# A change to a kernel

A Trainium2 kernel in raw Bass. Each change is traced through the code before it is run; then its result is given, and at the end why.

## The inputs

From the reference program:

~~~python
kernel_name = 'mk_cond_resid_d2_seqx_r8_0d1b16'
~~~

The reference program's inputs, by name, type and shape:

~~~text
x: float32 [8, 128, 512]
itok_Bx16_0_63: int32 [8, 16]
itok_B_207_1644: int32 [8]
itok_B_0_7: int32 [8]
L0_cond_Wq: float32 [4096, 512]
L0_cond_Wk: float32 [1024, 512]
L0_cond_Wv: float32 [1024, 512]
L0_cond_Wo: float32 [512, 4096]
L0_cond_q_norm_w: float32 [128]
L0_cond_k_norm_w: float32 [128]
L0_cond_k_cache: float32 [64, 32, 8, 128]
L0_cond_v_cache: float32 [64, 32, 8, 128]
L1_cond_W: float32 [512, 512]
L1_cond_Wr: float32 [8, 512]
L1_cond_A: float32 [8, 16, 512]
L1_cond_B: float32 [8, 512, 16]
~~~

## The kernel

This version passes the check below. Parts that the changes do not touch are left out, as marked.

~~~python
from contextlib import ExitStack
import numpy as np
import concourse.bass as bass
from concourse import mybir
F32 = mybir.dt.float32
F32R = mybir.dt.float32r
BF16 = mybir.dt.bfloat16
I32 = mybir.dt.int32
U32 = mybir.dt.uint32
ALU = mybir.AluOpType
ACT = mybir.ActivationFunctionType
AX_X = mybir.AxisListType.X
P = 128
B = 8
S = 128
HID = 512
D = 128
HALF = D // 2
HK = 8
REP = 4
HQ = HK * REP
PAGES, PSIZE, NPP = 64, 32, 16
L = PSIZE * NPP
KEYS = L + S
# ... lines 25 to 27 left out
KC = HID // P
QW = REP * D
WW = QW + 2 * D
NH = REP + 1
G = HK * B
# ... lines 33 to 38 stand in the diff
LANG_BIAS = 5.0
LORA_SCALING = 32.0 / 16.0
THETA = 10000.0
C_INVF = 0
C_IDENT = C_INVF + HALF
C_EXPERT = C_IDENT + P
C_ROW = C_EXPERT + E
C_SLOT = C_ROW + 1
C_END = C_SLOT + 1
I_BLOCK = 0
I_LEN = I_BLOCK + B * CT
I_LANG = I_LEN + B
I_END = I_LANG + B
TWO_PI = 2.0 * np.pi
TWO_PI_A = 6.28125
TWO_PI_B = float(np.float32(int((TWO_PI - TWO_PI_A) * 2**20) / 2**20))
TWO_PI_C = float(np.float32(TWO_PI - TWO_PI_A - TWO_PI_B))
PI_BELOW = 3.1415925
UNITS = ["O", "T0", "Q", "T1", "Y", "T2", "QT", "KTC", "KV", "KTN", "T3", "TN"]
NU = len(UNITS)
NBANK = 4
TURN_X = {(6, "Q"): 0, (6, "KV"): 1, (7, "Q"): 2, (7, "QT"): 3, (7, "KTC"): 4, (7, "KTN"): 5, (7, "KV"): 6}
def attention_lora(nc, xT, x, wqkv, wo, kv, normw, kpos, consts, ints, w1, wB, out):
    with ExitStack() as ctx:
        def sb(name, shape, dt=F32):
            return ctx.enter_context(nc.sbuf_tensor(name, shape, dt))
        def sem(name):
            return ctx.enter_context(nc.semaphore(name))
        xt_hi, xt_lo = sb("xt_hi", [P, KC, B * S], F32R), sb("xt_lo", [P, KC, B * S], F32R)
        w_raw = sb("w_raw", [P, KC * WW])
        w_hi, w_lo = sb("w_hi", [P, KC * WW], F32R), sb("w_lo", [P, KC * WW], F32R)
        wo_raw = sb("wo_raw", [P, REP * HID])
        wo_hi, wo_lo = sb("wo_hi", [P, REP * HID], F32R), sb("wo_lo", [P, REP * HID], F32R)
        kv_raw = sb("kv_raw", [P, 2, CT, 2 * D])
        y = sb("y", [P, B, HID])
        mask = sb("mask", [P, B, KEYS], BF16)
        cos = sb("cos", [P, B, HALF])
        sin = sb("sin", [P, B, D])
        cst = sb("cst", [P, C_END])
        cin = sb("cin", [P, I_END], I32)
        nw = sb("nw", [P, NH, D])
        raw = sb("raw", [P, 2, WW])
        wr = sb("wr", [P, NH, D])
        u = sb("u", [P, NH, D])
        rot = sb("rot", [P, NH, D])
        m2 = sb("m2", [P, NH, D])
        qt_hi, qt_lo = sb("qt_hi", [P, QW], F32R), sb("qt_lo", [P, QW], F32R)
        kt_hi, kt_lo = sb("kt_hi", [P, KEYS], F32R), sb("kt_lo", [P, KEYS], F32R)
# ... lines 87 to 93 stand in the diff
        recip = sb("recip", [P, 2, REP])
# ... lines 95 to 97 left out
        mhalf = sb("mhalf", [P, NH])
        pos = sb("pos", [P, B])
# ... lines 100 to 105 stand in the diff
        logits = sb("logits", [P, B, E])
        top = sb("top", [P, B, 8])
        topi = sb("topi", [P, B, 8], U32)
        topf = sb("topf", [P, B, 2])
        gd = sb("gd", [P, B])
        ge = sb("ge", [P, B])
        gs = sb("gs", [P, B])
        gw = sb("gw", [P, 2, B])
        gate = sb("gate", [P, 2, B, E])
        ident = cst[:, C_IDENT:C_IDENT + P]
        wh = w_hi[:].rearrange("p (k n) -> p k n", k=KC)
        wl = w_lo[:].rearrange("p (k n) -> p k n", k=KC)
        wrw = w_raw[:].rearrange("p (k n) -> p k n", k=KC)
# ... lines 119 to 140 stand in the diff
        def has(i, off):
            return not isinstance(i, int) or 0 <= i + off < G
        def wait(eng, s, i, off, per=1, nth=None):
            add = off * per + (per if nth is None else nth)
            if isinstance(i, int):
                if i + off >= 0:
                    eng.wait_ge(s, i * per + add)
            else:
                eng.wait_ge(s, (i if per == 1 else i * per) + add)
# ... lines 150 to 154 left out
        def bank(unit):
            return ps_w[:, UNITS.index(unit) % NBANK, :]
# ... lines 157 to 162 stand in the diff
            n = UNITS.index(unit)
            while True:
                n -= NBANK
                if n < 0:
                    n, b = n + NU, b - 1
                if b < -2:
                    return
                s, per, nth, off = FREES[UNITS[n]]
                if turned(i, b, UNITS[n]) is not None:
                    pe.wait_ge(d_xlo, B + turned(i, b, UNITS[n]) + 1)
                    return
                if has(i, b + off):
                    wait(pe, s, i, b + off, per, nth)
                    return
# ... lines 177 to 183 stand in the diff
            for k, (a_hi, a_lo, b_hi, b_lo) in enumerate(pairs):
                if before is not None:
                    before(k)
                nc.tensor.matmul(out_ap, a_hi, b_hi, start=start and k == 0, stop=False)
# ... lines 188 to 213 stand in the diff
                sp.wait_ge(d_wolo, h * 4)
                sp.dma_start(wo_raw[:], wo[h]).then_inc(s_woraw, 16)
            with sp.Fori(1, HK) as h:
                next_weights(h)
            sp.wait_ge(d_wlo, HK * SPLITS)
            sp.dma_start(w_raw[:, 0:KC * WL], w1[:, :]).then_inc(s_wraw, 16)
            sp.wait_ge(d_wolo, HK * 4)
# ... lines 221 to 229 stand in the diff
            def gather(b):
                pool.wait_ge(d_rows, 1)
                nc.gpsimd.tensor_scalar(rows[:, b % B, :], rows[:, b % B, :], float(PAGES * PSIZE), None,
                                        ALU.add).then_inc(p_rows, 1)
# ... lines 234 to 283 left out
                gather_dma(0, b)
# ... lines 285 to 291 stand in the diff
            with pool.Fori(B, G - B, B) as i:
# ... lines 293 to 297 left out
        def _(act):
            def split_w(k0, k1, c0, c1):
                nc.scalar.activation(wh[:, k0:k1, c0:c1], wrw[:, k0:k1, c0:c1], ACT.Copy).then_inc(a_whi, 1)
            def split_wo(h):
# ... lines 302 to 310 stand in the diff
                    act.wait_ge(pe_xt, c + 1)
                    nc.scalar.activation(xt_hi[:, :, c * S:(c + 1) * S], bank(unit).rearrange("p (k s) -> p k s", k=KC),
                                         ACT.Copy).then_inc(a_xhi, 1)
            def step(i, b):
# ... lines 315 to 323 left out
                def probs(h):
                    wait(act, pe_t, i, b, 4, h + 1)
                    nc.scalar.activation(pt_hi[:, 0:CT, h, :], bank(f"T{h}").rearrange("p (t q) -> p t q", t=CT),
                                         ACT.Copy).then_inc(a_pt, 1)
                def query_weights(k):
                    if has(i, B):
                        if k == 0:
# ... lines 331 to 336 stand in the diff
                        act.wait_ge(s_woraw, i * 2 + 16)
# ... lines 338 to 351 left out
                if has(i, b):
                    exps(0)
                    norm(0)
                    exps(1)
# ... lines 356 to 365 stand in the diff
                    norm(2)
                if b == 1:
                    output_weights(2)
# ... lines 369 to 374 stand in the diff
                    output_weights(3)
                if b == B - 3:
                    query_weights(0)
                if b == B - 2 and has(i, B):
# ... lines 379 to 389 stand in the diff
                    norm(3)
                if b == 0:
# ... lines 392 to 402 stand in the diff
                    wait(act, pe_qt, i, g1)
                    nc.scalar.activation(qt_hi[:], bank("QT"), ACT.Copy).then_inc(a_qt, 1)
# ... lines 405 to 410 left out
                if has(i, b):
# ... lines 412 to 418 stand in the diff
                act.wait_ge(s_w0[k], 16)
                split_w(k, k + 1, 0, QW)
            split_w(0, KC // 2, QW, WW)
            split_w(KC // 2, KC, QW, WW)
            act.wait_ge(d_ang, 1)
            ang = ps[:, 0, 0:B * HALF].rearrange("p (b d) -> p b d", b=B)
# ... lines 425 to 430 stand in the diff
                for b in range(B):
# ... lines 432 to 456 stand in the diff
                return nc.vector.tensor_tensor(out_ap, full, hi.bitcast(F32), ALU.subtract)
            def split_w(k0, k1, c0, c1):
                low(wl[:, k0:k1, c0:c1], wrw[:, k0:k1, c0:c1], wh[:, k0:k1, c0:c1]).then_inc(d_wlo, 1)
            def split_wo(i, h):
                dve.wait_ge(a_wohi, (i >> 1) + (h + 1))
# ... lines 462 to 471 stand in the diff
                    dve.wait_ge(a_xhi, B + c + 1)
                    low(xt_lo[:, :, c * S:(c + 1) * S], bank(unit).rearrange("p (k s) -> p k s", k=KC),
                        xt_hi[:, :, c * S:(c + 1) * S]).then_inc(d_xlo, 1)
            def step(i, b):
# ... lines 476 to 494 left out
                def query_weights(k):
                    if has(i, B):
                        dve.wait_ge(a_whi, next_split(i, k))
                        split_w(k, k + 1, 0, QW)
                def key_value_weights(c):
# ... lines 500 to 505 stand in the diff
                    over_sum(0)
                if has(i, g1):
# ... lines 508 to 513 stand in the diff
                    query_weights(2)
                if has(i, b):
# ... lines 516 to 524 stand in the diff
                    wait(dve, p_wr, i, g1)
                    wait(dve, d_ss, i, g1)
# ... lines 527 to 530 left out
                if has(i, g1):
                    wait(dve, d_u, i, g1)
# ... lines 533 to 538 stand in the diff
                    split_wo(i, 2)
# ... lines 540 to 543 left out
                if b == B - 3:
                    query_weights(0)
                if b == B - 2:
# ... lines 547 to 558 stand in the diff
                    nc.vector.tensor_tensor(yb, bank("Y"), yb, ALU.add).then_inc(d_y, 1)
                if b == 0:
# ... lines 561 to 571 stand in the diff
                    wait(dve, a_qt, i, g1)
                    low(qt_lo[:], bank("QT"), qt_hi[:]).then_inc(d_qt, 1)
# ... lines 574 to 585 left out
            def tab(ins):
                ins.then_inc(d_gate, 1)
                n_tab[0] += 1
                dve.wait_ge(d_gate, n_tab[0])
# ... lines 590 to 601 left out
            tab(nc.vector.tensor_tensor(ang, cst[:, C_INVF:C_INVF + HALF].unsqueeze(1).to_broadcast([P, B, HALF]),
# ... lines 603 to 689 stand in the diff
                c = turned(i, b, unit)
# ... lines 691 to 693 left out
                wait_bank(pe, i, b, unit)
# ... lines 695 to 700 stand in the diff
                def scores(h):
# ... lines 702 to 710 left out
                    for n, (a, c) in enumerate(((qh, kt_hi), (qh, kt_lo), (ql, kt_hi))):
                        for half in range(2):
# ... lines 713 to 718 stand in the diff
                    for t in range(CT):
                        last = nc.tensor.transpose(bank(f"T{h}")[:, t * S:(t + 1) * S], ps[:, h, t * P:(t + 1) * P], ident)
                    last.then_inc(pe_t, 1)
# ... lines 722 to 727 stand in the diff
                    wait_bank(pe, i, b, "O")
                    three_passes(bank("O"), [(v_hi[:, t, :], v_lo[:, t, :],
# ... lines 730 to 735 stand in the diff
                if has(i, g2):
                    if isinstance(i, int) and i == 0:
                        pe.wait_ge(d_xlo, min(g2, B - 1) + 1)
# ... lines 739 to 761 left out
                if has(i, g1):
# ... lines 763 to 769 left out
                    for t in range(CT):
                        last = nc.tensor.transpose(bank("KTC")[:, t * P:(t + 1) * P], kv_raw[:, g1 % 2, t, 0:D], ident)
# ... lines 772 to 777 stand in the diff
                    if g2 == B:
                        pe.wait_ge(d_wlo, next_split(i, SPLITS - 1))
                    wait_bank(pe, i, b, "KV")
# ... lines 781 to 789 stand in the diff
                    wait_bank(pe, i, b, "TN")
                    for h in range(REP):
                        last = nc.tensor.transpose(bank("TN")[:, h * S:(h + 1) * S], ps[:, h, L:KEYS], ident)
# ... lines 793 to 797 left out
            with pe.Fori(B, G - B, B) as i:
                for b in range(B):
# ... lines 800 to 850 stand in the diff
    from concourse.bass_utils import run_bass_kernel_spmd as _run
# ... lines 852 to 856 left out
    xT = x.transpose(2, 0, 1).reshape(KC, P, 2, B * S // 2).transpose(2, 1, 0, 3).reshape(2, P, -1)
# ... lines 858 to 871 left out
    kpos = np.empty((P, KEYS), np.float32)
# ... lines 873 to 888 left out
~~~

## The check

Each version is built for the chip and then run in the instruction-level simulator with its race detector on. The run must end, and the outputs must be finite and agree with the reference within bounds. A version can fail by a data race, a semaphore race, a deadlock, NaN or inf, wrong values, a read of memory that it has not written, or a refusal by the build. The simulator fills memory that was never written with NaN and refuses most reads of bytes that still belong to an earlier tile.

## Change 1, to the kernel above

~~~diff
--- before.py
+++ after.py
@@ -33,6 +33,8 @@
 E, R = 8, 16
 ER = E * R
 WL = HID + ER + E
+WLH = WL // 2
+HB = B // 2
 SCALE = 1.0 / float(np.sqrt(D))
 NORM_EPS = 1e-6
 MASKED = -1e30
@@ -87,7 +89,6 @@
         v_hi, v_lo = sb("v_hi", [P, KT, D], F32R), sb("v_lo", [P, KT, D], F32R)
         ps = sb("ps", [P, REP, KEYS])
         pt_hi, pt_lo = sb("pt_hi", [P, KT, REP, S], F32R), sb("pt_lo", [P, KT, REP, S], F32R)
-        res = sb("res", [P, 2, HID])
         o_hi, o_lo = sb("o_hi", [P, REP * S], F32R), sb("o_lo", [P, REP * S], F32R)
         negmax = sb("negmax", [P, 2, REP])
         rowsum = sb("rowsum", [P, 2, REP])
@@ -100,6 +101,7 @@
         lenf = sb("lenf", [P, B])
         langf = sb("langf", [P, B])
         halfpi = sb("halfpi", [P, 1])
+        unused = sb("unused", [P, 1])
         blkf = sb("blkf", [P, B, CT])
         rows = sb("rows", [P, B, CT], I32)
         lang_bias = sb("lang_bias", [P, B, E])
@@ -119,22 +121,23 @@
         ps_s = ctx.enter_context(nc.psum_tensor("ps_s", [P, 2, 2, 512], F32))
         ps_w = ctx.enter_context(nc.psum_tensor("ps_w", [P, NBANK, 512], F32))
         s_ints, s_cst, s_tables = sem("ints_landed"), sem("consts_landed"), sem("norms_and_key_numbers_landed")
-        s_x0, s_x1, s_y, s_out = sem("x0_landed"), sem("x1_landed"), sem("y_landed"), [sem("out_stored0"), sem("out_stored1")]
+        s_xt = [sem(f"x_transposed{n}_landed") for n in range(3)]
+        s_y, s_out = [sem("x_first_half_landed"), sem("x_second_half_landed")], sem("out_stored")
         s_w0 = [sem(f"first_wqkv{k}_landed") for k in range(KC)]
         s_wraw, s_woraw = sem("wqkv_landed"), sem("wo_landed")
         s_kv = [sem("kv0_landed"), sem("kv1_landed")]
         pe_q, pe_kv, pe_qt, pe_ktc, pe_ktn = sem("pe_q"), sem("pe_kv"), sem("pe_qt"), sem("pe_ktc"), sem("pe_ktn")
         pe_s, pe_t, pe_tn, pe_o, pe_y = sem("pe_s"), sem("pe_t"), sem("pe_tn"), sem("pe_o"), sem("pe_y")
-        pe_xt, pe_ar, pe_ht, pe_out = sem("pe_xt"), sem("pe_ar"), sem("pe_ht"), sem("pe_out")
+        pe_xt, pe_base, pe_ar, pe_ht, pe_out = sem("pe_xt"), sem("pe_base"), sem("pe_ar"), sem("pe_ht"), sem("pe_out")
         a_xhi, a_whi, a_wohi = sem("a_xhi"), sem("a_whi"), sem("a_wohi")
         a_sincos, a_exp, a_q, a_kv, a_sq = sem("a_sincos"), sem("a_exp"), sem("a_q"), sem("a_kv"), sem("a_sq")
         a_qt, a_ktc, a_ktn, a_pt, a_norm, a_o = sem("a_qt"), sem("a_ktc"), sem("a_ktn"), sem("a_pt"), sem("a_norm"), sem("a_o")
-        a_h, a_ge, a_ht = sem("a_h"), sem("a_ge"), sem("a_ht")
+        a_table, a_h, a_ge, a_ht = sem("a_table"), sem("a_h"), sem("a_ge"), sem("a_ht")
         d_tab, d_xlo, d_wlo, d_wolo, d_rows = sem("d_tab"), sem("d_xlo"), sem("d_wlo"), sem("d_wolo"), sem("d_rows")
-        d_mask, d_ang, d_ss, d_u, d_m2 = sem("d_mask"), sem("d_ang"), sem("d_ss"), sem("d_u"), sem("d_m2")
+        d_mask, d_bias, d_ang, d_ss, d_u, d_m2 = sem("d_mask"), sem("d_bias"), sem("d_ang"), sem("d_ss"), sem("d_u"), sem("d_m2")
         d_qt, d_ktc, d_ktn, d_max, d_pt = sem("d_qt"), sem("d_ktc"), sem("d_ktn"), sem("d_max"), sem("d_pt")
         d_recip, d_olo, d_y = sem("d_recip"), sem("d_olo"), sem("d_y")
-        d_gate, d_lg, d_gd, d_hg, d_ht, d_fin = sem("d_gate"), sem("d_lg"), sem("d_gd"), sem("d_hg"), sem("d_ht"), sem("d_fin")
+        d_base, d_gate, d_lg, d_gd, d_hg, d_ht, d_fin = sem("d_base"), sem("d_gate"), sem("d_lg"), sem("d_gd"), sem("d_hg"), sem("d_ht"), sem("d_fin")
         d_mark, p_mark = sem("d_mark"), sem("p_mark")
         p_init, p_ms, p_rstd, p_wr, p_m1, p_rot = sem("p_init"), sem("p_ms"), sem("p_rstd"), sem("p_wr"), sem("p_m1"), sem("p_rot")
         p_vhi, p_v, p_rows = sem("p_vhi"), sem("p_v"), sem("p_rows")
@@ -157,6 +160,10 @@
         FREES = {"O": (d_olo, 1, 1, -1), "T0": (d_pt, 5, 1, 0), "Q": (a_q, 1, 1, 2), "T1": (d_pt, 5, 2, 0),
                  "QT": (d_qt, 1, 1, 1), "KTC": (d_ktc, 1, 1, 1), "KTN": (d_ktn, 1, 1, 1), "Y": (d_y, 1, 1, -1),
                  "T2": (d_pt, 5, 3, 0), "KV": (a_kv, 1, 1, 2), "T3": (d_pt, 5, 4, 0), "TN": (d_pt, 5, 5, 0)}
+        def first_steps_x(i, b):
+            if not isinstance(i, int) or i > 0 or b < -1 or b > 3:
+                return ()
+            return (2, 3) if b < 0 else (b + 4,)
         def turned(i, b, unit):
             return TURN_X.get((b, unit)) if isinstance(i, int) and i == G - B else None
         def wait_bank(pe, i, b, unit):
@@ -177,7 +184,6 @@
         def next_split(i, k):
             return (i >> 3) * SPLITS + (SPLITS + k + 1)
         SPLITS = KC + 2
-        LAST_TURN = 3
         def three_passes(out_ap, pairs, start=True, stop=True, before=None):
             n = len(pairs)
             last = None
@@ -188,26 +194,41 @@
                 nc.tensor.matmul(out_ap, a_hi, b_lo, start=False, stop=False)
                 last = nc.tensor.matmul(out_ap, a_lo, b_hi, start=False, stop=stop and k == n - 1)
             return last
+        def last_step(i, b):
+            return isinstance(i, int) and i == G - B and b == B
+        def base_banks(b):
+            if b == B - 1:
+                return [(ps_s[:, 1, 0, :], slice(0, HID))]
+            return [(ps_s[:, b % 2, 0, 0:WLH], slice(0, WLH)), (ps_s[:, b % 2, 1, 0:HID - WLH], slice(WLH, HID))]
         def expert_bank(b):
-            return ps_s[:, b % 2, b // 2 % 2, 0:ER + E]
+            return ps_s[:, b % 2, 1, HID - WLH:WLH]
         def result_bank(b):
-            n = b % 6
-            return ps_w[:, 2 + n, :] if n < 2 else ps_s[:, n % 2, (n - 2) // 2, :]
+            return ps_w[:, 2 + b % 2, :] if b < HB + 2 else ps_s[:, 0, b % 2, :]
+        kpos_stage = raw[:, 1, 0:KEYS]
+        def xt_stage(half, c0, c1):
+            return y[:, half * HB:(half + 1) * HB, :].rearrange("p b h -> p (b h)").rearrange(
+                "p (k n) -> p k n", k=KC)[:, :, c0 * S:c1 * S]
         hflat = ps[:].rearrange("p h k -> p (h k)")
         block = ctx.enter_context(nc.Block())
         @block.sync
         def _(sp):
+            def x_transposed(n, half, c0, c1):
+                sp.dma_start(xt_stage(half, c0, c1), xT[half].rearrange("p (k n) -> p k n", k=KC)[:, :, c0 * S:c1 * S]
+                             ).then_inc(s_xt[n], 16)
             sp.dma_start(cin[:], ints[:, :]).then_inc(s_ints, 16)
             sp.dma_start(cst[:], consts[:, :]).then_inc(s_cst, 16)
-            sp.dma_start(y[:, 0:B // 2, :].rearrange("p b h -> p (b h)"), xT[0]).then_inc(s_x0, 16)
+            x_transposed(0, 0, 0, 2)
             for k in range(KC):
                 sp.dma_start(wrw[:, k, :], wqkv[0].rearrange("p (k n) -> p k n", k=KC)[:, k, :]).then_inc(s_w0[k], 16)
+            sp.dma_start(kpos_stage, kpos[:, :]).then_inc(s_tables, 16)
             sp.dma_start(nw[:].rearrange("p h d -> p (h d)"), normw[:, :]).then_inc(s_tables, 16)
-            sp.dma_start(rot[:].rearrange("p h d -> p (h d)"), kpos[:, :]).then_inc(s_tables, 16)
-            sp.dma_start(y[:, B // 2:B, :].rearrange("p b h -> p (b h)"), xT[1]).then_inc(s_x1, 16)
+            x_transposed(1, 0, 2, 4)
+            x_transposed(2, 1, 0, 4)
             sp.dma_start(wo_raw[:], wo[0]).then_inc(s_woraw, 16)
-            sp.wait_ge(d_xlo, B)
-            sp.dma_start(y[:], x.rearrange("b s h -> s b h")).then_inc(s_y, 16)
+            for half in range(2):
+                sp.wait_ge(d_xlo, (half + 1) * HB)
+                sp.dma_start(y[:, half * HB:(half + 1) * HB, :], x[half * HB:(half + 1) * HB].rearrange("b s h -> s b h")
+                             ).then_inc(s_y[half], 16)
             def next_weights(h):
                 sp.wait_ge(d_wlo, h * SPLITS)
                 sp.dma_start(w_raw[:], wqkv[h]).then_inc(s_wraw, 16)
@@ -221,9 +242,8 @@
             sp.dma_start(wo_raw[:, 0:HID], wB[:, :]).then_inc(s_woraw, 16)
             for b in range(B):
                 sp.wait_ge(d_fin, b + 1)
-                sp.dma_start(out[b], res[:, b % 2, :]).then_inc(s_out[b % 2], 16)
-            for stored in s_out:
-                sp.wait_ge(stored, 16 * B // 2)
+                sp.dma_start(out[b], y[:, b, :]).then_inc(s_out, 16)
+            sp.wait_ge(s_out, 16 * B)
         @block.gpsimd
         def _(pool):
             nc.gpsimd.memset(mhalf[:], -0.5).then_inc(p_init, 1)
@@ -285,7 +305,6 @@
             pool.wait_ge(s_tables, 32)
             pool.wait_ge(a_sincos, 2)
             pool.wait_ge(d_tab, 1)
-            pool.wait_ge(d_mask, B)
             pool.wait_ge(p_init, 1)
             for b in range(-2, B):
                 step(0, b)
@@ -302,9 +321,14 @@
                 c = slice(h * HID, (h + 1) * HID)
                 nc.scalar.activation(wo_hi[:, c], wo_raw[:, c], ACT.Copy).then_inc(a_wohi, 1)
             def split_x(b):
-                half, c = b // (B // 2), b % (B // 2)
-                src = y[:, half * (B // 2):(half + 1) * (B // 2), :].rearrange("p b h -> p (b h)").rearrange("p (k n) -> p k n", k=KC)
-                nc.scalar.activation(xt_hi[:, :, b * S:(b + 1) * S], src[:, :, c * S:(c + 1) * S], ACT.Copy).then_inc(a_xhi, 1)
+                half, c = b // HB, b % HB
+                if b == 0 or b == 2 or b == HB:
+                    act.wait_ge(s_xt[(b > 0) + (b > 2)], 16)
+                nc.scalar.activation(xt_hi[:, :, b * S:(b + 1) * S], xt_stage(half, c, c + 1), ACT.Copy).then_inc(a_xhi, 1)
+            def expert_products(b):
+                act.wait_ge(pe_ar, b + 1)
+                act.wait_ge(d_lg, b + 1)
+                nc.scalar.activation(hflat[:, b * ER:(b + 1) * ER], expert_bank(b)[:, 0:ER], ACT.Copy).then_inc(a_h, 1)
             def turn_x(i, b, unit):
                 c = turned(i, b, unit)
                 if c is not None:
@@ -331,6 +355,13 @@
                             wait(act, pe_q, i, B - 1)
                             act.wait_ge(s_wraw, i * 2 + 16)
                         split_w(k, k + 1, 0, QW)
+                def second_layer_weights(n):
+                    if last_head:
+                        k = (b - (B - 2)) * 2 + n
+                        if k == 0:
+                            wait(act, pe_kv, i, B - 1)
+                            act.wait_ge(s_wraw, 16 * HK)
+                        nc.scalar.activation(w_hi[:, k * WL:(k + 1) * WL], w_raw[:, k * WL:(k + 1) * WL], ACT.Copy).then_inc(a_whi, 1)
                 def output_weights(h):
                     if h == 0:
                         wait(act, pe_y, i, -1)
@@ -356,10 +387,18 @@
                     norm(1)
                 if b == B - 2:
                     query_weights(3)
+                if last_step(i, b):
+                    expert_products(0)
                 if has(i, b - 1):
                     wait(act, pe_o, i, b - 1)
                     wait(act, pe_y, i, b - 2)
                     nc.scalar.activation(o_hi[:], bank("O"), ACT.Copy).then_inc(a_o, 1)
+                if last_step(i, b):
+                    act.wait_ge(pe_s, 4 * G)
+                    act.wait_ge(s_woraw, 16 * (HK + 1))
+                    nc.scalar.activation(kt_hi[:, 0:HID], wo_raw[:, 0:HID], ACT.Copy).then_inc(a_wohi, 1)
+                    expert_products(1)
+                    expert_products(2)
                 if has(i, b):
                     probs(0)
                     exps(2)
@@ -369,6 +408,8 @@
                 if has(i, g2):
                     wait(act, pe_q, i, g2)
                     wait(act, d_u, i, g2 - 2)
+                    if isinstance(i, int) and i == 0 and g2 == 1:
+                        act.wait_ge(d_mask, B)
                     nc.scalar.activation(raw[:, g2 % 2, 0:QW], bank("Q"), ACT.Copy).then_inc(a_q, 1)
                 turn_x(i, b, "Q")
                 if b == 1:
@@ -379,11 +420,10 @@
                     wait(act, pe_kv, i, B - 1)
                     split_w(0, KC // 2, QW, WW)
                     split_w(KC // 2, KC, QW, WW)
-                if isinstance(i, int) and i == 0 and b <= 0:
-                    for c in (b * 2 + 6, b * 2 + 7):
-                        if c == B // 2:
-                            act.wait_ge(s_x1, 16)
-                        split_x(c)
+                if b in (B - 2, B - 1):
+                    second_layer_weights(0)
+                for c in first_steps_x(i, b):
+                    split_x(c)
                 if has(i, b):
                     probs(1)
                     exps(3)
@@ -392,11 +432,8 @@
                     output_weights(0)
                 if b == B - 3:
                     query_weights(1)
-                if b == B - 2 and last_head:
-                    wait(act, pe_kv, i, B - 1)
-                    act.wait_ge(s_wraw, 16 * HK)
-                    for k in range(KC):
-                        nc.scalar.activation(w_hi[:, k * WL:(k + 1) * WL], w_raw[:, k * WL:(k + 1) * WL], ACT.Copy).then_inc(a_whi, 1)
+                if b in (B - 2, B - 1):
+                    second_layer_weights(1)
                 if has(i, b):
                     probs(2)
                 if has(i, g1):
@@ -412,7 +449,8 @@
                     probs(3)
                     wait(act, pe_tn, i, b)
                     nc.scalar.activation(pt_hi[:, CT, :, :].rearrange("p h q -> p (h q)"), bank("TN"), ACT.Copy).then_inc(a_pt, 1)
-            act.wait_ge(s_x0, 16)
+            act.wait_ge(p_init, 1)
+            nc.scalar.activation(unused[:], mhalf[:, 0:1], ACT.Sin).then_inc(a_table, 1)
             split_x(0)
             split_x(1)
             for k in range(KC):
@@ -425,6 +463,8 @@
             absang = ps[:, 1, 0:B * HALF].rearrange("p (b d) -> p b d", b=B)
             nc.scalar.activation(sin[:, :, 0:HALF], ang, ACT.Sin).then_inc(a_sincos, 1)
             nc.scalar.activation(cos[:], absang, ACT.Sin, bias=halfpi[:, 0:1], scale=-1.0).then_inc(a_sincos, 1)
+            act.wait_ge(a_table, 1)
+            nc.scalar.activation(unused[:], mhalf[:, 0:1], ACT.Exp).then_inc(a_table, 1)
             for b in range(-2, B):
                 step(0, b)
             with act.Fori(B, G - B, B) as i:
@@ -432,25 +472,22 @@
                     step(i, b)
             for b in range(B + 1):
                 step(G - B, b)
-            act.wait_ge(s_woraw, 16 * (HK + 1))
-            act.wait_ge(pe_y, G)
-            nc.scalar.activation(wo_hi[:, 0:HID], wo_raw[:, 0:HID], ACT.Copy).then_inc(a_wohi, 1)
-            def expert_products(b):
-                act.wait_ge(pe_ar, b + 1)
-                act.wait_ge(d_lg, b + 1)
-                nc.scalar.activation(hflat[:, b * ER:(b + 1) * ER], expert_bank(b)[:, 0:ER], ACT.Copy).then_inc(a_h, 1)
-            for b in range(B - 1):
-                expert_products(b)
-                if b == LAST_TURN:
-                    act.wait_ge(pe_xt, B)
-                    nc.scalar.activation(xt_hi[:, :, (B - 1) * S:B * S], ps_w[:, 0, :].rearrange("p (k s) -> p k s", k=KC),
-                                         ACT.Copy).then_inc(a_xhi, 1)
-            expert_products(B - 1)
-            act.wait_ge(d_gd, 1)
-            nc.scalar.activation(ge[:], gd[:], ACT.Exp).then_inc(a_ge, 1)
-            for c in range(2):
+            def second_expert(c):
+                act.wait_ge(d_gd, c + 1)
+                nc.scalar.activation(ge[:, c * HB:(c + 1) * HB], gd[:, c * HB:(c + 1) * HB], ACT.Exp).then_inc(a_ge, 1)
+            def gated(c):
                 act.wait_ge(pe_ht, c + 1)
                 nc.scalar.activation(pt_hi[:, c, :, :].rearrange("p h q -> p (h q)"), ps_w[:, c, :], ACT.Copy).then_inc(a_ht, 1)
+            expert_products(3)
+            act.wait_ge(pe_xt, B)
+            nc.scalar.activation(xt_hi[:, :, (B - 1) * S:B * S], ps_w[:, 0, :].rearrange("p (k s) -> p k s", k=KC),
+                                 ACT.Copy).then_inc(a_xhi, 1)
+            second_expert(0)
+            for b in range(HB, B):
+                expert_products(b)
+            gated(0)
+            second_expert(1)
+            gated(1)
         @block.vector
         def _(dve):
             def low(out_ap, full, hi):
@@ -462,10 +499,22 @@
                 c = slice(h * HID, (h + 1) * HID)
                 low(wo_lo[:, c], wo_raw[:, c], wo_hi[:, c]).then_inc(d_wolo, 1)
             def split_x(b):
-                half, c = b // (B // 2), b % (B // 2)
-                src = y[:, half * (B // 2):(half + 1) * (B // 2), :].rearrange("p b h -> p (b h)").rearrange("p (k n) -> p k n", k=KC)
+                half, c = b // HB, b % HB
                 dve.wait_ge(a_xhi, b + 1)
-                low(xt_lo[:, :, b * S:(b + 1) * S], src[:, :, c * S:(c + 1) * S], xt_hi[:, :, b * S:(b + 1) * S]).then_inc(d_xlo, 1)
+                low(xt_lo[:, :, b * S:(b + 1) * S], xt_stage(half, c, c + 1), xt_hi[:, :, b * S:(b + 1) * S]).then_inc(d_xlo, 1)
+            def masks(b0, b1):
+                for b in range(b0, b1):
+                    nc.vector.tensor_scalar(mask[:, b, :], kpos_stage, lenf[:, b:b + 1], MASKED, ALU.is_ge,
+                                            ALU.mult).then_inc(d_mask, 1)
+            def biased(b):
+                dve.wait_ge(pe_ar, b + 1)
+                nc.vector.tensor_tensor(logits[:, b, :], expert_bank(b)[:, ER:ER + E], lang_bias[:, b, :],
+                                        ALU.add).then_inc(d_lg, 1)
+            def add_base(b):
+                if b == B - 1:
+                    dve.wait_ge(pe_base, 1)
+                for product, cols in base_banks(b):
+                    nc.vector.tensor_tensor(y[:, b, cols], product, y[:, b, cols], ALU.add).then_inc(d_base, 1)
             def turn_x(i, b, unit):
                 c = turned(i, b, unit)
                 if c is not None:
@@ -500,6 +549,15 @@
                     if has(i, B):
                         dve.wait_ge(a_whi, next_split(i, KC + c))
                         split_w(c * KC // 2, (c + 1) * KC // 2, QW, WW)
+                def second_layer_weights(n):
+                    if last_head:
+                        k = (b - (B - 2)) * 2 + n
+                        dve.wait_ge(a_whi, SPLITS * HK + k + 1)
+                        c = slice(k * WL, (k + 1) * WL)
+                        low(w_lo[:, c], w_raw[:, c], w_hi[:, c]).then_inc(d_wlo, 1)
+                first_group = isinstance(i, int) and i == 0 and b == -2
+                if isinstance(i, int) and i == 0 and b == 0:
+                    dve.wait_ge(d_mask, B)
                 if has(i, b):
                     rowmax(0)
                     rowmax(1)
@@ -508,6 +566,9 @@
                     wait(dve, a_sq, i, g1)
                     wait(dve, p_rstd, i, g1 - 1)
                     nc.vector.tensor_reduce(sumsq[:], u[:], AX_X, ALU.add).then_inc(d_ss, 1)
+                if first_group:
+                    dve.wait_ge(s_tables, 32)
+                    masks(0, B - 2)
                 if b == 1:
                     split_wo(i, 1)
                 if b == B - 2:
@@ -516,9 +577,19 @@
                     over_sum(1)
                 if b == B - 2:
                     query_weights(3)
+                if last_step(i, b):
+                    dve.wait_ge(d_bias, B)
+                    biased(0)
+                    add_base(0)
                 if has(i, b - 1):
                     wait(dve, a_o, i, b - 1)
                     low(o_lo[:], bank("O"), o_hi[:]).then_inc(d_olo, 1)
+                if last_step(i, b):
+                    dve.wait_ge(a_wohi, 4 * HK + 1)
+                    low(kt_lo[:, 0:HID], wo_raw[:, 0:HID], kt_hi[:, 0:HID]).then_inc(d_wolo, 1)
+                    for c in (1, 2):
+                        biased(c)
+                        add_base(c)
                 if has(i, b):
                     rowmax(2)
                 if has(i, g1):
@@ -533,6 +604,8 @@
                     wait(dve, p_rot, i, g1 - 1, 2)
                     nc.vector.tensor_tensor(m2[:], u[:], sin[:, g1 % B, :].unsqueeze(1).to_broadcast([P, NH, D]),
                                             ALU.mult).then_inc(d_m2, 1)
+                if first_group:
+                    masks(B - 2, B)
                 if has(i, b):
                     probs(0)
                 if b == 1:
@@ -547,12 +620,15 @@
                     key_value_weights(0)
                     key_value_weights(1)
                 turn_x(i, b, "Q")
-                if isinstance(i, int) and i == 0 and b <= 0:
-                    for c in (b * 2 + 6, b * 2 + 7):
-                        split_x(c)
+                if b in (B - 2, B - 1):
+                    second_layer_weights(0)
+                for c in first_steps_x(i, b):
+                    split_x(c)
                 if has(i, b):
                     probs(1)
                     over_sum(3)
+                if isinstance(i, int) and i == 0 and b > 0 and (b - 1) % HB == 0:
+                    dve.wait_ge(s_y[(b - 1) // HB], 16)
                 if has(i, b - 1):
                     wait(dve, pe_y, i, b - 1)
                     yb = y[:, (b - 1) % B, :]
@@ -561,11 +637,8 @@
                     split_wo(i, 0)
                 if b == B - 3:
                     query_weights(1)
-                if b == B - 2 and last_head:
-                    for k in range(KC):
-                        dve.wait_ge(a_whi, SPLITS * HK + k + 1)
-                        c = slice(k * WL, (k + 1) * WL)
-                        low(w_lo[:, c], w_raw[:, c], w_hi[:, c]).then_inc(d_wlo, 1)
+                if b in (B - 2, B - 1):
+                    second_layer_weights(1)
                 if has(i, b):
                     probs(2)
                 if has(i, g1):
@@ -603,87 +676,93 @@
                                         pos[:].unsqueeze(2).to_broadcast([P, B, HALF]), ALU.mult))
             tab(nc.vector.tensor_scalar(whole, ang, float(1.0 / TWO_PI), None, ALU.mult))
             tab(nc.vector.tensor_copy(turns, whole))
-            for part in (TWO_PI_A, TWO_PI_B, TWO_PI_C):
+            def less_turns(part):
                 tab(nc.vector.scalar_tensor_tensor(out=ang, in0=turns, scalar=-part, in1=ang, op0=ALU.mult, op1=ALU.add))
-            tab(nc.vector.tensor_scalar(ang, ang, PI_BELOW, -PI_BELOW, ALU.min, ALU.max))
-            nc.vector.scalar_tensor_tensor(out=absang, in0=ang, scalar=-1.0, in1=ang, op0=ALU.mult, op1=ALU.max).then_inc(d_ang, 1)
+            def query_weights(k):
+                dve.wait_ge(a_whi, k + 1)
+                split_w(k, k + 1, 0, QW)
             split_x(0)
             split_x(1)
-            for k in range(KC):
-                dve.wait_ge(a_whi, k + 1)
-                split_w(k, k + 1, 0, QW)
+            less_turns(TWO_PI_A)
+            query_weights(0)
+            less_turns(TWO_PI_B)
+            query_weights(1)
+            less_turns(TWO_PI_C)
+            query_weights(2)
+            tab(nc.vector.tensor_scalar(ang, ang, PI_BELOW, -PI_BELOW, ALU.min, ALU.max))
+            query_weights(3)
             for c in range(2):
                 dve.wait_ge(a_whi, KC + c + 1)
                 split_w(c * KC // 2, (c + 1) * KC // 2, QW, WW)
+            nc.vector.scalar_tensor_tensor(out=absang, in0=ang, scalar=-1.0, in1=ang, op0=ALU.mult, op1=ALU.max).then_inc(d_ang, 1)
+            tab(nc.vector.tensor_copy(langf[:], cin[:, I_LANG:I_END]))
+            for b in range(B):
+                nc.vector.tensor_scalar(lang_bias[:, b, :], cst[:, C_EXPERT:C_ROW], langf[:, b:b + 1], LANG_BIAS,
+                                        ALU.is_equal, ALU.mult).then_inc(d_bias, 1)
             dve.wait_ge(a_sincos, 2)
             nc.vector.tensor_scalar(sin[:, :, HALF:D], sin[:, :, 0:HALF], -1.0, None, ALU.mult).then_inc(d_tab, 1)
-            dve.wait_ge(s_tables, 32)
-            for b in range(B):
-                nc.vector.tensor_scalar(mask[:, b, :], rot[:].rearrange("p h d -> p (h d)"), lenf[:, b:b + 1], MASKED, ALU.is_ge,
-                                        ALU.mult).then_inc(d_mask, 1)
-            tab(nc.vector.tensor_copy(langf[:], cin[:, I_LANG:I_END]))
             dve.wait_ge(d_tab, 1)
-            dve.wait_ge(d_mask, B)
             for b in range(-2, B):
-                if b == 1:
-                    dve.wait_ge(s_y, 16)
                 step(0, b)
             with dve.Fori(B, G - B, B) as i:
                 for b in range(B):
                     step(i, b)
             for b in range(B + 1):
                 step(G - B, b)
-            for b in range(B):
-                nc.vector.tensor_scalar(lang_bias[:, b, :], cst[:, C_EXPERT:C_ROW], langf[:, b:b + 1], LANG_BIAS,
-                                        ALU.is_equal, ALU.mult).then_inc(d_mask, 1)
-            dve.wait_ge(d_mask, 2 * B)
-            dve.wait_ge(a_wohi, 4 * HK + 1)
-            low(wo_lo[:, 0:HID], wo_raw[:, 0:HID], wo_hi[:, 0:HID]).then_inc(d_wolo, 1)
-            def biased(b):
-                dve.wait_ge(pe_ar, b + 1)
-                nc.vector.tensor_tensor(logits[:, b, :], expert_bank(b)[:, ER:ER + E], lang_bias[:, b, :],
-                                        ALU.add).then_inc(d_lg, 1)
-            for b in range(B - 1):
-                biased(b)
-                if b == LAST_TURN:
-                    dve.wait_ge(a_xhi, 2 * B)
-                    low(xt_lo[:, :, (B - 1) * S:B * S], ps_w[:, 0, :].rearrange("p (k s) -> p k s", k=KC),
-                        xt_hi[:, :, (B - 1) * S:B * S]).then_inc(d_xlo, 1)
-            biased(B - 1)
-            n_tab2 = n_tab[0]
-            for b in range(B):
-                dve.wait_ge(d_lg, b + 1)
-                nc.vector.max(out=top[:, b, :], in_=logits[:, b, :]).then_inc(d_gate, 1)
-            for b in range(B):
-                dve.wait_ge(d_gate, n_tab2 + b + 1)
-                nc.vector.max_index(out=topi[:, b, :], in_max=top[:, b, :], in_values=logits[:, b, :]).then_inc(d_gate, 1)
-            n_tab[0] = n_tab2 + 2 * B
-            dve.wait_ge(d_gate, n_tab[0])
-            nc.vector.tensor_tensor(gd[:].unsqueeze(2), top[:, :, 1:2], top[:, :, 0:1], ALU.subtract).then_inc(d_gd, 1)
-            tab(nc.vector.tensor_copy(topf[:], topi[:, :, 0:2]))
-            dve.wait_ge(a_ge, 1)
-            tab(nc.vector.tensor_scalar(gs[:], ge[:], 1.0, None, ALU.add))
-            tab(nc.vector.reciprocal(gd[:], gs[:]))
-            tab(nc.vector.tensor_scalar(gw[:, 0, :], gd[:], LORA_SCALING, None, ALU.mult))
-            tab(nc.vector.tensor_tensor(gw[:, 1, :], gw[:, 0, :], ge[:], ALU.mult))
-            for c in range(2):
-                tab(nc.vector.tensor_tensor(gate[:, c, :, :], cst[:, C_EXPERT:C_ROW].unsqueeze(1).to_broadcast([P, B, E]),
-                                            topf[:, :, c:c + 1].to_broadcast([P, B, E]), ALU.is_equal))
-                tab(nc.vector.tensor_tensor(gate[:, c, :, :], gate[:, c, :, :], gw[:, c, :].unsqueeze(2).to_broadcast([P, B, E]), ALU.mult))
-            tab(nc.vector.tensor_tensor(gate[:, 0, :, :], gate[:, 0, :, :], gate[:, 1, :, :], ALU.add))
-            dve.wait_ge(a_h, B)
-            hh = hflat[:, 0:B * ER].rearrange("p (e r) -> p e r", r=R)
-            nc.vector.tensor_tensor(hh, hh, gate[:, 0, :, :].rearrange("p b e -> p (b e)").unsqueeze(2).to_broadcast([P, B * E, R]),
-                                    ALU.mult).then_inc(d_hg, 1)
-            for c in range(2):
+            def gates(c):
+                half = slice(c * HB, (c + 1) * HB)
+                for b in range(c * HB, (c + 1) * HB):
+                    dve.wait_ge(d_lg, b + 1)
+                    nc.vector.max(out=top[:, b, :], in_=logits[:, b, :]).then_inc(d_gate, 1)
+                n_tab[0] += HB
+                dve.wait_ge(d_gate, n_tab[0])
+                for b in range(c * HB, (c + 1) * HB):
+                    nc.vector.max_index(out=topi[:, b, :], in_max=top[:, b, :], in_values=logits[:, b, :]).then_inc(d_gate, 1)
+                nc.vector.tensor_tensor(gd[:, half].unsqueeze(2), top[:, half, 1:2], top[:, half, 0:1], ALU.subtract).then_inc(d_gd, 1)
+                n_tab[0] += HB
+                dve.wait_ge(d_gate, n_tab[0])
+                tab(nc.vector.tensor_copy(topf[:, half, :], topi[:, half, 0:2]))
+                for n in range(2):
+                    tab(nc.vector.tensor_tensor(gate[:, n, half, :], cst[:, C_EXPERT:C_ROW].unsqueeze(1).to_broadcast([P, HB, E]),
+                                                topf[:, half, n:n + 1].to_broadcast([P, HB, E]), ALU.is_equal))
+                dve.wait_ge(a_ge, c + 1)
+                tab(nc.vector.tensor_scalar(gs[:, half], ge[:, half], 1.0, None, ALU.add))
+                tab(nc.vector.reciprocal(gd[:, half], gs[:, half]))
+                tab(nc.vector.tensor_scalar(gw[:, 0, half], gd[:, half], LORA_SCALING, None, ALU.mult))
+                tab(nc.vector.tensor_tensor(gw[:, 1, half], gw[:, 0, half], ge[:, half], ALU.mult))
+                for n in range(2):
+                    tab(nc.vector.tensor_tensor(gate[:, n, half, :], gate[:, n, half, :],
+                                                gw[:, n, half].unsqueeze(2).to_broadcast([P, HB, E]), ALU.mult))
+                tab(nc.vector.tensor_tensor(gate[:, 0, half, :], gate[:, 0, half, :], gate[:, 1, half, :], ALU.add))
+                dve.wait_ge(a_h, (c + 1) * HB)
+                hh = hflat[:, c * HB * ER:(c + 1) * HB * ER].rearrange("p (e r) -> p e r", r=R)
+                nc.vector.tensor_tensor(hh, hh, gate[:, 0, half, :].rearrange("p b e -> p (b e)").unsqueeze(2).to_broadcast([P, HB * E, R]),
+                                        ALU.mult).then_inc(d_hg, 1)
+            def gated(c):
                 dve.wait_ge(a_ht, c + 1)
                 low(pt_lo[:, c, :, :].rearrange("p h q -> p (h q)"), ps_w[:, c, :],
                     pt_hi[:, c, :, :].rearrange("p h q -> p (h q)")).then_inc(d_ht, 1)
-            for b in range(B):
+            def add_experts(b):
                 dve.wait_ge(pe_out, b + 1)
-                if b >= 2:
-                    dve.wait_ge(s_out[b % 2], 16 * (b // 2))
-                nc.vector.tensor_tensor(res[:, b % 2, :], result_bank(b), y[:, b, :], ALU.add).then_inc(d_fin, 1)
+                nc.vector.tensor_tensor(y[:, b, :], result_bank(b), y[:, b, :], ALU.add).then_inc(d_fin, 1)
+            biased(3)
+            add_base(3)
+            dve.wait_ge(a_xhi, 2 * B)
+            low(xt_lo[:, :, (B - 1) * S:B * S], ps_w[:, 0, :].rearrange("p (k s) -> p k s", k=KC),
+                xt_hi[:, :, (B - 1) * S:B * S]).then_inc(d_xlo, 1)
+            gates(0)
+            for b in range(HB, B - 1):
+                biased(b)
+                add_base(b)
+            biased(B - 1)
+            gated(0)
+            gates(1)
+            add_base(B - 1)
+            for b in range(HB // 2):
+                add_experts(b)
+            gated(1)
+            for b in range(HB // 2, B):
+                add_experts(b)
         @block.tensor
         def _(pe):
             def turn_x(i, b, unit):
@@ -695,6 +774,28 @@
                 for k in range(KC):
                     last = nc.tensor.transpose(bank(unit)[:, k * S:(k + 1) * S], y[:, c, k * P:(k + 1) * P], ident)
                 last.then_inc(pe_xt, 1)
+            w1h = w_hi[:, 0:KC * WL].rearrange("p (k n) -> p k n", k=KC)
+            w1l = w_lo[:, 0:KC * WL].rearrange("p (k n) -> p k n", k=KC)
+            def x_tiles(b, c0, c1):
+                return [(xt_hi[:, k, b * S:(b + 1) * S], xt_lo[:, k, b * S:(b + 1) * S], w1h[:, k, c0:c1], w1l[:, k, c0:c1])
+                        for k in range(KC)]
+            def free_second_layer(b):
+                pe.wait_ge(d_xlo, B + b + 1)
+                if b < 2:
+                    pe.wait_ge(d_max, 4 * G - 1 + b)
+                else:
+                    pe.wait_ge(a_h, b - 1)
+                    pe.wait_ge(d_base, 2 * (b - 1))
+            def second_layer(b):
+                if b == 0:
+                    pe.wait_ge(d_wlo, SPLITS * HK + KC)
+                free_second_layer(b)
+                for k, (a_hi, a_lo, b_hi, b_lo) in enumerate(x_tiles(b, 0, WL)):
+                    for n, (a, w) in enumerate(((a_hi, b_hi), (a_hi, b_lo), (a_lo, b_hi))):
+                        for half in range(2):
+                            last = nc.tensor.matmul(ps_s[:, b % 2, half, 0:WLH], a, w[:, half * WLH:(half + 1) * WLH],
+                                                    start=k == 0 and n == 0, stop=k == KC - 1 and n == 2)
+                last.then_inc(pe_ar, 1)
             def step(i, b):
                 g1, g2 = b + 1, b + 2
                 tok = slice(g2 % B * S, (g2 % B + 1) * S)
@@ -713,6 +814,10 @@
                             last = nc.tensor.matmul(ps_s[:, h % 2, half, 0:KH], a, c[:, half * KH:(half + 1) * KH],
                                                     start=n == 0, stop=n == 2)
                     last.then_inc(pe_s, 1)
+                first_keys = isinstance(i, int) and i == 0 and b == -1
+                def turn_new_keys():
+                    wait_bank(pe, i, b, "KTN")
+                    nc.tensor.transpose(bank("KTN")[:, 0:S], rot[:, REP, :], ident).then_inc(pe_ktn, 1)
                 def turn_probs(h):
                     wait(pe, a_norm, i, b, 4, h + 1)
                     wait_bank(pe, i, b, f"T{h}")
@@ -722,6 +827,8 @@
                 if has(i, b):
                     scores(0)
                     scores(1)
+                if last_step(i, b):
+                    second_layer(0)
                 if has(i, b - 1):
                     wait(pe, d_pt, i, b - 1, 5)
                     wait(pe, p_v, i, b - 1, 2)
@@ -730,6 +837,9 @@
                                               pt_hi[:, t, :, :].rearrange("p h q -> p (h q)"),
                                               pt_lo[:, t, :, :].rearrange("p h q -> p (h q)")) for t in range(KT)]
                                  ).then_inc(pe_o, 1)
+                if last_step(i, b):
+                    second_layer(1)
+                    second_layer(2)
                 if has(i, b):
                     scores(2)
                     turn_probs(0)
@@ -772,6 +882,8 @@
                     last.then_inc(pe_ktc, 1)
                 turn_x(i, b, "QT")
                 turn_x(i, b, "KTC")
+                if first_keys:
+                    turn_new_keys()
                 if has(i, g2):
                     if b == -2:
                         pe.wait_ge(d_wlo, SPLITS)
@@ -781,9 +893,8 @@
                     three_passes(bank("KV")[:, 0:2 * D], [(xt_hi[:, k, tok], xt_lo[:, k, tok], wh[:, k, QW:WW], wl[:, k, QW:WW])
                                                           for k in range(KC)]).then_inc(pe_kv, 1)
                 turn_x(i, b, "KV")
-                if has(i, g1):
-                    wait_bank(pe, i, b, "KTN")
-                    nc.tensor.transpose(bank("KTN")[:, 0:S], rot[:, REP, :], ident).then_inc(pe_ktn, 1)
+                if has(i, g1) and not first_keys:
+                    turn_new_keys()
                 turn_x(i, b, "KTN")
                 if has(i, b):
                     turn_probs(3)
@@ -800,51 +911,38 @@
                     step(i, b)
             for b in range(B + 1):
                 step(G - B, b)
-            w1h = w_hi[:, 0:KC * WL].rearrange("p (k n) -> p k n", k=KC)
-            w1l = w_lo[:, 0:KC * WL].rearrange("p (k n) -> p k n", k=KC)
-            def x_tiles(b, c0, c1):
-                return [(xt_hi[:, k, b * S:(b + 1) * S], xt_lo[:, k, b * S:(b + 1) * S], w1h[:, k, c0:c1], w1l[:, k, c0:c1])
-                        for k in range(KC)]
-            def expert_products(b):
-                pe.wait_ge(d_xlo, B + b + 1)
-                if b >= NBANK:
-                    pe.wait_ge(a_h, b - NBANK + 1)
-                three_passes(expert_bank(b), x_tiles(b, HID, WL)).then_inc(pe_ar, 1)
-            def base(b):
-                if b >= 6:
-                    pe.wait_ge(d_fin, b - 6 + 1)
-                three_passes(result_bank(b), x_tiles(b, 0, HID), stop=False)
-            def lora(b):
-                pe.wait_ge(d_ht, b // NBANK + 1)
-                c, j = b // 4, b % 4
-                three_passes(result_bank(b), [(pt_hi[:, c, j, :], pt_lo[:, c, j, :], wo_hi[:, 0:HID], wo_lo[:, 0:HID])],
-                             start=False).then_inc(pe_out, 1)
-            pe.wait_ge(d_wlo, SPLITS * HK + KC)
-            pe.wait_ge(d_max, 4 * G)
-            for b in range(LAST_TURN + 1):
-                expert_products(b)
+            second_layer(3)
             pe.wait_ge(d_y, G)
             for k in range(KC):
                 last = nc.tensor.transpose(ps_w[:, 0, k * S:(k + 1) * S], y[:, B - 1, k * P:(k + 1) * P], ident)
             last.then_inc(pe_xt, 1)
-            for b in range(LAST_TURN + 1, B - 1):
-                expert_products(b)
-            base(0)
-            expert_products(B - 1)
-            base(1)
-            pe.wait_ge(a_h, B)
-            for b in range(2, 6):
-                base(b)
-            pe.wait_ge(d_hg, 1)
-            for c in range(2):
-                for j in range(4):
-                    b = 4 * c + j
+            for b in range(HB, B - 1):
+                second_layer(b)
+            free_second_layer(B - 1)
+            three_passes(expert_bank(B - 1), x_tiles(B - 1, HID, WL)).then_inc(pe_ar, 1)
+            def turn_gated(c):
+                pe.wait_ge(d_hg, c + 1)
+                for j in range(HB):
+                    b = c * HB + j
                     last = nc.tensor.transpose(ps_w[:, c, j * S:(j + 1) * S], hflat[:, b * ER:(b + 1) * ER], ident)
                 last.then_inc(pe_ht, 1)
+            def lora(b):
+                c, j = b // HB, b % HB
+                if j == 0:
+                    pe.wait_ge(d_ht, c + 1)
+                if 2 <= b < HB + 2:
+                    pe.wait_ge(d_fin, b - 1)
+                if b == HB + 2:
+                    pe.wait_ge(d_base, 2 * B - 1)
+                three_passes(result_bank(b), [(pt_hi[:, c, j, :], pt_lo[:, c, j, :], kt_hi[:, 0:HID], kt_lo[:, 0:HID])]
+                             ).then_inc(pe_out, 1)
+            turn_gated(0)
+            three_passes(base_banks(B - 1)[0][0], x_tiles(B - 1, 0, HID)).then_inc(pe_base, 1)
             pe.wait_ge(d_wolo, 4 * HK + 1)
-            for b in range(B):
-                if b >= 6:
-                    base(b)
+            lora(0)
+            lora(1)
+            turn_gated(1)
+            for b in range(2, B):
                 lora(b)
 def kernel(**inputs):
     import concourse.bacc as _bacc
~~~

### Trace

1. Hunks in order.
- `WLH = 324`, `HB = 4`; `res` removed, `unused` added.
- New semaphores `s_xt[0..2]`, `s_y[0..1]`, one `s_out`, `pe_base`, `a_table`, `d_bias`, `d_base`.
- `first_steps_x` reschedules `split_x`; new `last_step`, `base_banks`, `expert_bank`, `result_bank`; `kpos` is staged in `raw[:, 1, 0:KEYS]`.
- SP: xT in three DMAs, x reloaded per half, stores from `y`.
- Pool: `d_mask` wait removed.
- ACT: weight split spread over b = 6, 7; wB into `kt_hi`; dummy `Sin`/`Exp`; new tail.
- DVE: masks, `add_base`, reordered prologue, `gates(c)`, in-place `add_experts`.
- PE: `second_layer`, `turn_new_keys` moved for b = -1, new tail.

2. x staging. `s_xt[0]` covers b = 0, 1, `s_xt[1]` b = 2, 3, `s_xt[2]` b = 4..7. `s_xt[(b > 0) + (b > 2)]` gives 0, 1, 2 for b = 0, 2, 4. `first_steps_x` returns () at -2, (2, 3) at -1, and 4, 5, 6, 7 at b = 0..3. Totals stay 8.

3. Does PE need a tile before it is split? PE Q for g2 waits `d_xlo >= min(g2, 7) + 1`. Step b = 0 needs tiles 0..2, the last of them split at -1. Step 2 needs tile 4, split at step 0. Step 5 needs tile 7, split at step 3. Every split is earlier.

4. Reload of `y`. Half 0 waits `d_xlo >= 4`, half 1 `d_xlo >= 8`; each DVE low follows `a_xhi`, so the ACT reads are covered too. DVE waits `s_y[0]` at b = 1 and `s_y[1]` at b = 5, ahead of the adds into `y[:, 0]` and `y[:, 4]`.

5. `kpos_stage`. KEYS = 640 fits WW = 768. The masks follow `dve.wait_ge(s_tables, 32)`. ACT overwrites `raw[:, 1, 0:QW]` at g2 = 1 after `act.wait_ge(d_mask, B)`; the KV copy of that step is left out. Pool's dropped wait guarded `rot`, which no longer holds `kpos`.

6. Prologue. The dummy `Exp` rewrites `unused` after `a_table >= 1`. `p_init >= 1` follows the `mhalf` memset, the first printed Pool instruction. ACT's six `split_w` precede its `d_ang` wait, so DVE's `a_whi` waits are met. The `absang` instruction follows the clamp's `tab` wait.

7. KTN moved at b = -1. `bank` index: KV 8 → 0, KTN 9 → 1, different banks. `wait_bank` for KTN goes to T2 (has(0, -1) false), then T0, then b = -2 KTN (has(0, -1) false), T2, T0, and returns. Bank 1 had no earlier user. The wait that orders `rot` for the transpose is left out.

8. Second-layer weights. k = 0, 1 at b = 6 and 2, 3 at b = 7; DVE waits `a_whi >= 48 + k + 1`. PE waits `d_wlo >= 52`. `wait(act, pe_kv, i, B - 1)` gives 64, produced in PE step 5.

9. `second_layer` banks. Half 0 holds columns 0..323, half 1 columns 324..647: base in 0..187, experts in 188..323 (136 = ER + E). Each bank has one `start`. Bank `ps_s[:, b % 2, 1]` is read by DVE `biased(b)`, ACT `expert_products(b)` and now DVE `add_base(b)`.

10. Can ACT and DVE read that bank together? ACT waits only `pe_ar >= b + 1` and `d_lg >= b + 1`, so its copy of columns 188..315 is released when `biased(b)` completes. DVE then runs `add_base(b)`: first `ps_s[:, b % 2, 0, 0:WLH]`, then `ps_s[:, b % 2, 1, 0:HID - WLH]`. `add_base` has no `a_h` wait, and `expert_products` has no `d_base` wait. For b = 0..6 the two reads of one bank, all 128 partitions, are unordered. The Trainium skill, "PSUM — Partial Sum Buffer", states that a ScalarE read with a VectorE read on one bank and quadrant raises a collision, at disjoint columns too. This is a bank conflict, first at b = 0 in step 8 of the last head.

11. Same-engine chain on `y[:, b]`. The last Y add of `y[:, 7]` comes at step 8; `add_base(7)` follows `pe_base`, and PE passed `d_y >= G` before that matmul. `add_base(0..6)` follow `pe_ar`, after `d_xlo >= B + b + 1`, which follows the PE transposes of `y[:, b]`. For `add_experts(b)` after `add_base(b)`: `lora(0)` follows `d_ht >= 1`, issued after `add_base(0..6)`, and `lora(6)` waits `d_base >= 15`. PE's `d_base >= 12` wait at b = 7 covers b = 0..5.

12. Base for b = 7. It writes `ps_s[:, 1, 0]` after `free_second_layer(7)` (`a_h >= 6`, `d_base >= 12`), which frees b = 5. It runs while ACT and DVE may read `ps_s[:, 1, 1]`, a different bank.

13. `result_bank(6)`, `result_bank(7)` are `ps_s[:, 0, 0]` and `ps_s[:, 0, 1]`. `d_base >= 15` frees the DVE reads; ACT's read for b = 6 is covered by `d_hg >= 2`, after `a_h >= 8`. `lora(b)` for 2..5 waits `d_fin >= b - 1`.

14. `ps_s` release. `d_max >= 255 + b` gives 255 for slot 0 and 256 for slot 1. Whether `rowmax` is the last reader of those banks lies in left-out lines; the old code waited `d_max >= 256` for both.

15. `hflat`. ACT's `expert_products(0)` now writes `ps` in step 8 before the O copy. PE's TN transposes of step 7 were waited on by ACT through `pe_tn`, and ACT's own `norm` precede those transposes. `turn_gated(0)` writes `ps_w[:, 0]` after `d_hg >= 1`, behind the x turn's `d_xlo >= 16`.

16. `kt_hi` overwrite follows `pe_s >= 256`; DVE follows `a_wohi >= 33`. Stores wait `d_fin`, and `s_out` is waited only at the full 128.

17. Deadlock in the tail? DVE `gates(0)` needs `a_ge >= 1` and `a_h >= 4`, both available before ACT's b = 4. PE `second_layer(6)` needs `a_h >= 5`, `d_base >= 10`, after `gates(0)`. `turn_gated(0)` follows expert 7, and ACT's `gated(0)` follows `expert_products(7)`. No cycle forms. In step 8, `second_layer(2)` needs `a_h >= 1`, `d_base >= 2`, both issued before the O reads.

18. Weighing. Counts, bank indices and waits in the printed lines agree everywhere except step 10, where the old ordering `d_lg` kept ACT and DVE apart and the new `add_base` read escapes it on every schedule. The forecast is a PSUM bank conflict on `ps_s[:, 0, 1]` at b = 0, with the reservation that two reads may go unreported.

Verdict before the run: it fails with a data race (chance of passing: 36 in 100).

### Result

The version failed with a data race.

~~~text
PsumBankConflict: PSUM bank conflict (core 0): Activation READ(ps_s) and the earlier DVE READ(ps_s) both use PSUM bank 1, partitions 0-31, and nothing orders them: the earlier instruction is DVE instruction #1732 and engine Activation is only synchronized with DVE instructions through #1730.
Prior Instruction I-4123 : DVE TensorTensor out=[dt.float32@y_set+324:[[4096, 128], [1, 188]]] in=[dt.float32@ps_s_set+512:[[2048, 128], [1, 188]], dt.float32@y_set+324:[[4096, 128], [1, 188]]] op=AluOpType.add  update:S[d_base]++1
Current Instruction I-2423 : ACT Activation wait:S[d_lg]>=1 out=[dt.float32@ps_set:[[2560, 128], [1, 128]]] in=[dt.float32@ps_s_set+700:[[2048, 128], [1, 128]], 0, 1, 0] func=ActivationFunctionType.Copy  update:S[a_h]++1
~~~

## Trying a fix

Step 10 found this fault. The current Activation is `expert_products(0)`, reading `ps_s` from 700 after `d_lg` 1; DVE #1732, the second instruction of `add_base(0)`, reads from 512 in bank 1. ACT is synchronized only through #1730. It needs the `d_base` count, for samples 0 to 6.

~~~diff
--- before.py
+++ after.py
@@ -329,4 +329,6 @@
                 act.wait_ge(pe_ar, b + 1)
                 act.wait_ge(d_lg, b + 1)
+                if b < B - 1:
+                    act.wait_ge(d_base, 2 * (b + 1))
                 nc.scalar.activation(hflat[:, b * ER:(b + 1) * ER], expert_bank(b)[:, 0:ER], ACT.Copy).then_inc(a_h, 1)
             def turn_x(i, b, unit):
~~~

`add_base` adds two to `d_base` for each of samples 0 to 6, so the wait covers both reads before ACT's copy. Sample 7 keeps `d_lg`: its base lies in another bank, and waiting for `pe_base` there would close a cycle through `turn_gated(0)` and `gates(0)`'s successors. DVE's early adds need no later ACT work, so no deadlock is expected. The remaining risk is a second fault behind the first, for example around the `d_max` wait of 255 or the reuse of `hflat`. Chance of passing: 75 in 100.

The patched version passed the check.

The pass bears out the added order between the two reads; the patched version was not run on a chip. The wait cures the fault and gives up ACT's copy overlapping `add_base(b)` for samples 0 to 6. By the printed lines, waiting for `a_h` >= b + 1 before the second read of `add_base(b)` would do too (not run). The forecast misplaces its cycle: a wait for `pe_base` closes none, since `turn_gated(0)` needs only `d_hg` 1, which does not depend on `expert_products(7)`. A wait for `d_base` 15 would close one: DVE's `gated(0)` and `gates(1)` need `expert_products(7)` and precede `add_base(7)`.

## Why change 1 failed

The rule comes from the Trainium skill, "PSUM — Partial Sum Buffer": two engines must not use one bank and quadrant at once, reads and disjoint columns included. In the kernel before the change, `biased(b)` was DVE's only printed read of `expert_bank(b)` between PE's write and ACT's copy, so `d_lg` sufficed.

By that page, reads that overlap on a chip raise an error: status 1004 and mostly wrong data (not run on a chip).

The trace in hindsight. Step 10 decided it, and it holds. The result settles step 18's reservation: two reads of one bank are reported. Steps 5, 7 and 14 rested openly on left-out lines (the KV copy, the `rot` wait, the last reader of the score banks), and step 15 leaned on the unprinted `norm`. The patched version keeps those lines unchanged, so the check finds no fault there. The trace named no second fault, and the run of the patched version showed none.

To carry over. When a change packs two results into one PSUM bank, or adds an access to a bank, list every TensorE, ScalarE and VectorE access per bank and quadrant, not per column range. Check that each two accesses by different engines are ordered, in either direction; a wait for several accesses of one engine must count up to the last of them, not just the first.
